# A change to a kernel

A Trainium2 kernel in Tile. Each change is traced through the code before it is run; then its result is given, and at the end why.

## The inputs

From the reference program:

~~~python
kernel_name = 'mk_conv_preact_d2_conv_nhwc96_b5f0bb'
~~~

The reference program's inputs, by name, type and shape:

~~~text
x: float32 [64, 56, 56, 96]
L0_conv_w_qkv: float32 [96, 288]
L0_conv_b_qkv: float32 [288]
L0_conv_rel_pos: float32 [3, 169]
L0_conv_w_out: float32 [96, 96]
L0_conv_b_out: float32 [96]
L1_conv_in_proj_w: float32 [384, 96]
L1_conv_conv_w: float32 [192, 1, 3, 3]
L1_conv_conv_b: float32 [192]
L1_conv_x_proj_weight: float32 [4, 38, 192]
L1_conv_dt_projs_weight: float32 [4, 192, 6]
L1_conv_dt_projs_bias: float32 [4, 192]
L1_conv_A_logs: float32 [768, 16]
L1_conv_Ds: float32 [768]
L1_conv_ln_gamma: float32 [192]
L1_conv_ln_beta: float32 [192]
L1_conv_out_proj_w: float32 [96, 192]
~~~

## The kernel

This version passes the check below.

~~~python
from contextlib import ExitStack
import concourse.bass as bass
import concourse.tile as tile
from concourse import mybir
from concourse._compat import with_exitstack
F32 = mybir.dt.float32
AF = mybir.ActivationFunctionType
ALU = mybir.AluOpType
AX = mybir.AxisListType
C = 96
HW = 56
L = HW * HW
TP, TJ = 112, 28
LJ = 7
WS, NW = 7, 8
WT = WS * WS
SL = 64
HEADS, HD = 3, 32
DI = 192
BLK = ((0, 128), (128, 64))
NS, DTR, KD = 16, 6, 4
XD = DTR + 2 * NS
GPB = 8
T = 784
NCH = L // T
LPC = T // HW
TB = ((0, 512), (512, T - 512))
HT = T // 2
GB = 2
PADW = HW + 2
RC = 8
CT = RC * HW
NRC = HW // RC
UNROLL = 2
@with_exitstack
def window_attention_then_selective_scan(ctx: ExitStack, tc: tile.TileContext, ins: dict, out: bass.AP):
    nc = tc.nc
    x = ins["x"]
    B = x.shape[0]
    ve, ac, gp, pe = nc.vector, nc.scalar, nc.gpsimd, nc.tensor
    const = ctx.enter_context(tc.tile_pool(name="const", bufs=1))
    img = ctx.enter_context(tc.tile_pool(name="img", bufs=1))
    att_p = ctx.enter_context(tc.tile_pool(name="att_p", bufs=2))
    lay = ctx.enter_context(tc.tile_pool(name="lay", bufs=2))
    scn = ctx.enter_context(tc.tile_pool(name="scn", bufs=2))
    dram = ctx.enter_context(tc.tile_pool(name="dram", bufs=2, space=bass.MemoryType.DRAM))
    ps_a = ctx.enter_context(tc.tile_pool(name="ps_a", bufs=2, space=bass.MemoryType.PSUM))
    ps_y = ctx.enter_context(tc.tile_pool(name="ps_y", bufs=1, space=bass.MemoryType.PSUM))
    ps_m = ctx.enter_context(tc.tile_pool(name="ps_m", bufs=2, space=bass.MemoryType.PSUM))
    queues = [nc.sync, nc.scalar]
    def load(name, rows=None):
        src = ins[name] if rows is None else ins[name][rows[0]:rows[0] + rows[1]]
        t = const.tile(list(src.shape), F32, name=f"c_{name}_{rows[0] if rows else 0}")
        queues[0].dma_start(out=t, in_=src)
        queues.reverse()
        return t
    ident = load("ident")
    group3 = load("group3")
    w_qkv = load("w_qkv")
    b_q = load("b_q")
    b_k = load("b_k")
    relb = load("relb")
    w_out = load("w_out")
    b_out = load("b_out")
    in_w = load("in_w")
    conv_w = [load("conv_w", r) for r in BLK]
    conv_b = [load("conv_b", r) for r in BLK]
    xp_w = [load("xp_w", r) for r in BLK]
    dt_w = load("dt_w")
    dt_b = [load("dt_b", r) for r in BLK]
    a_neg = load("a_log")
    d_skip = [load("d_skip", r) for r in BLK]
    gamma = [load("gamma", r) for r in BLK]
    beta = [load("beta", r) for r in BLK]
    out_w = [load("out_w", r) for r in BLK]
    ones = [load("ones", r) for r in ((0, 128), (0, 64))]
    spread = load("spread")
    gather = load("gather")
    sel_b = load("sel_b")
    sel_c = load("sel_c")
    b_v = const.tile([128, C], F32, name="b_v")
    nc.sync.dma_start(out=b_v, in_=ins["b_v"].partition_broadcast(128))
    eps = const.tile([128, 1], F32, name="eps")
    gp.memset(eps, 1e-5)
    ac.activation(a_neg, a_neg, AF.Exp)
    ve.tensor_scalar(a_neg, a_neg, -1.0, None, ALU.mult)
    d_sum = []
    for i, (_, n) in enumerate(BLK):
        t = const.tile([n, 1], F32, name=f"d_sum{i}")
        ve.tensor_reduce(t, d_skip[i], AX.X, ALU.add)
        d_sum.append(t)
    xn_w = [const.tile([C, NW, SL], F32, name=f"xn_w{i}") for i in range(2)]
    k_blk = const.tile([C, NW, HEADS, WT], F32, name="k_blk")
    att = [const.tile([128, 2, HEADS, 128], F32, name=f"att{i}") for i in range(2)]
    for t in (*xn_w, k_blk, *att):
        gp.memset(t, 0.0)
    turn = {"w": 0, "a": 0}
    def mm(rows, cols, name):
        t = ps_m.tile([128, 512], F32, tag="mm", name=name)
        return t[:rows, :cols]
    def groupnorm(xt):
        st = lay.tile([C, NRC, ve.BN_STATS_DIM], F32, name="gn_st")
        for r in range(NRC):
            ve.bn_stats(st[:, r, :], xt[:, r * CT:(r + 1) * CT])
        mv = lay.tile([C, ve.BN_AGGR_DIM], F32, name="gn_mv")
        ve.bn_aggr(mv, st)
        p1 = mm(C, 1, "gn_p1")
        pe.matmul(p1, group3, mv[:, 0:1], start=True, stop=True)
        gm = lay.tile([C, 1], F32, name="gn_gm")
        ve.tensor_copy(gm, p1)
        d2 = lay.tile([C, 1], F32, name="gn_d2")
        ve.tensor_tensor(d2, mv[:, 0:1], gm, ALU.subtract)
        ve.tensor_tensor(d2, d2, d2, ALU.mult)
        ve.tensor_tensor(d2, d2, mv[:, 1:2], ALU.add)
        p2 = mm(C, 1, "gn_p2")
        pe.matmul(p2, group3, d2, start=True, stop=True)
        rs = lay.tile([C, 1], F32, name="gn_rs")
        ac.activation(rs, p2, AF.Sqrt, bias=eps[:C])
        ve.reciprocal(rs, rs)
        return gm, rs
    def load_image(b):
        src = x[bass.ds(b, 1)].rearrange("o (p j) c -> p (o j) c", j=TJ)
        xt = img.tile([C, L], F32, tag="xt", name="xt", bufs=2)
        xt_j = xt.rearrange("c (p j) -> c j p", j=TJ)
        for j0 in range(0, TJ, LJ):
            xin = img.tile([TP, LJ, C], F32, tag="xin", name="xin", bufs=3)
            nc.sync.dma_start(out=xin, in_=src[:, j0:j0 + LJ])
            for a, n in ((0, 4), (4, LJ - 4)):
                ps = mm(C, n * TP, "x_t")
                for j in range(n):
                    pe.transpose(ps[:, j * TP:(j + 1) * TP], xin[:, a + j, :], ident[:TP, :TP])
                ac.copy(xt_j[:, j0 + a:j0 + a + n, :], ps.rearrange("c (j p) -> c j p", p=TP))
        return xt
    def attention(xt):
        gm, rs = groupnorm(xt)
        xt_v = xt.rearrange("c (i g j w) -> c g w i j", i=WS, g=NW, j=WS, w=NW)
        for g in range(NW):
            xw, kb = xn_w[turn["w"]], k_blk
            turn["w"] ^= 1
            for i in range(WS):
                ve.tensor_scalar(
                    xw[:, :, i * WS:(i + 1) * WS], xt_v[:, g, :, i, :], gm, rs, ALU.subtract, ALU.mult,
                )
            xwf = xw.rearrange("c w s -> c (w s)")
            pq = mm(C, 512, "pq")
            pe.matmul(pq, w_qkv[:, 0:C], xwf, start=True, stop=True)
            q = att_p.tile([C, NW, SL], F32, name="q")
            ve.tensor_scalar(q.rearrange("c w s -> c (w s)"), pq, b_q, HD ** -0.5, ALU.add, ALU.mult)
            pk = mm(C, 512, "pk")
            pe.matmul(pk, w_qkv[:, C:2 * C], xwf, start=True, stop=True)
            for h in range(HEADS):
                r = slice(h * HD, (h + 1) * HD)
                ac.activation(
                    kb[r, :, h, :], pk.rearrange("c (w s) -> c w s", s=SL)[r, :, :WT], AF.Identity, bias=b_k[r],
                )
            pv = mm(128, 4 * C, "pv")
            for p in range(4):
                pe.matmul(pv[:, p * C:(p + 1) * C], xwf[:, p * 128:(p + 1) * 128], w_qkv[:, 2 * C:],
                          start=True, stop=True)
            v = att_p.tile([128, 4, C], F32, name="v")
            ve.tensor_tensor(v, pv.rearrange("s (p c) -> s p c", c=C),
                             b_v.unsqueeze(1).to_broadcast([128, 4, C]), ALU.add)
            o_t = att_p.tile([C, 512], F32, tag="ow", name="o_t")
            for half in range(2):
                ps = mm(128, 2 * HEADS * WT, "sim")
                for p in range(2):
                    for w in range(2):
                        win = (half * 2 + p) * 2 + w
                        pe.matmul(
                            ps[w * SL:(w + 1) * SL, p * HEADS * WT:(p + 1) * HEADS * WT],
                            q[:, win, :], kb[:, win].rearrange("c h m -> c (h m)"), start=True, stop=True,
                        )
                s = att_p.tile([128, 2 * HEADS, WT], F32, name="s")
                sf = s.rearrange("n a m -> n (a m)")
                ve.tensor_tensor(
                    sf.rearrange("n (p a) -> n p a", p=2), ps.rearrange("n (p a) -> n p a", p=2),
                    relb.unsqueeze(1).to_broadcast([128, 2, HEADS * WT]), ALU.add,
                )
                mx = att_p.tile([128, 2 * HEADS], F32, name="mx")
                ve.tensor_reduce(mx, s, AX.X, ALU.max)
                ve.tensor_tensor(s, s, mx.unsqueeze(2).to_broadcast([128, 2 * HEADS, WT]), ALU.subtract)
                ac.activation(sf, sf, AF.Exp)
                rc = att_p.tile([128, 2 * HEADS], F32, name="rc")
                ve.tensor_reduce(rc, s, AX.X, ALU.add)
                ve.reciprocal(rc, rc)
                at = att[turn["a"]]
                turn["a"] ^= 1
                s4 = s.rearrange("n (p h) m -> n p h m", p=2)
                r4 = rc.rearrange("n (p h) -> n p h", p=2)
                for w in range(2):
                    r = slice(w * SL, (w + 1) * SL)
                    for p in range(2):
                        ve.tensor_tensor(
                            at[r, p, :, w * SL:w * SL + WT], s4[r, p],
                            r4[r, p].unsqueeze(2).to_broadcast([SL, HEADS, WT]), ALU.mult,
                        )
                po = mm(C, 256, "po")
                for p in range(2):
                    pt = mm(128, HEADS * 128, "att_t")
                    for h in range(HEADS):
                        pe.transpose(pt[:, h * 128:(h + 1) * 128], at[:, p, h, :], ident)
                    a_t = att_p.tile([128, HEADS, 128], F32, name="a_t")
                    ac.copy(a_t.rearrange("m h n -> m (h n)"), pt)
                    for h in range(HEADS):
                        pe.matmul(
                            po[h * HD:(h + 1) * HD, p * 128:(p + 1) * 128],
                            v[:, half * 2 + p, h * HD:(h + 1) * HD], a_t[:, h, :], start=True, stop=True,
                        )
                ac.copy(o_t[:, half * 256:(half + 1) * 256], po)
            pw = mm(C, 512, "pw")
            pe.matmul(pw, w_out, o_t, start=True, stop=True)
            res = att_p.tile([C, NW, SL], F32, tag="ow", name="res")
            ac.activation(res.rearrange("c w s -> c (w s)"), pw, AF.Identity, bias=b_out)
            for i in range(WS):
                gp.tensor_tensor(xt_v[:, g, :, i, :], xt_v[:, g, :, i, :],
                                 res[:, :, i * WS:(i + 1) * WS], ALU.add)
    def normed(xt, gm, rs, r):
        xn = lay.tile([C, CT], F32, name="xn")
        ve.tensor_scalar(xn, xt[:, r * CT:(r + 1) * CT], gm, rs, ALU.subtract, ALU.mult)
        return xn
    def conv_input(xt, gm, rs):
        pads = []
        for i, (_, n) in enumerate(BLK):
            pad = img.tile([n, PADW, PADW], F32, tag=f"y{i}", name=f"pad{i}")
            gp.memset(pad[:, 0, :], 0.0)
            gp.memset(pad[:, PADW - 1, :], 0.0)
            gp.memset(pad[:, 1:PADW - 1, 0:1], 0.0)
            gp.memset(pad[:, 1:PADW - 1, PADW - 1:PADW], 0.0)
            pads.append(pad)
        for r in range(NRC):
            xn = normed(xt, gm, rs, r)
            for i, (d0, n) in enumerate(BLK):
                ps = mm(n, CT, "xi")
                pe.matmul(ps, in_w[:, d0:d0 + n], xn, start=True, stop=True)
                ac.copy(pads[i][:, 1 + r * RC:1 + (r + 1) * RC, 1:1 + HW], ps.rearrange("d (h w) -> d h w", w=HW))
        us = []
        for i, (_, n) in enumerate(BLK):
            u = img.tile([n, HW, HW], F32, tag=f"u{i}", name=f"u{i}")
            for h0 in range(0, HW, HW // 2):
                o = u[:, h0:h0 + HW // 2, :]
                for tap in range(9):
                    src = pads[i][:, h0 + tap // 3:h0 + tap // 3 + HW // 2, tap % 3:tap % 3 + HW]
                    wt = conv_w[i][:, tap:tap + 1]
                    if tap == 0:
                        ve.tensor_scalar(o, src, wt, None, ALU.mult)
                    else:
                        ve.scalar_tensor_tensor(o, src, wt, o, ALU.mult, ALU.add)
                ac.activation(o, o, AF.Silu, bias=conv_b[i])
            us.append(u)
        return us
    def lines(t, k, c, first=0, count=LPC):
        l0 = c * LPC + first
        if k % 2 == 0:
            return t[:, l0:l0 + count, :]
        return t.rearrange("d h w -> d w h")[:, l0:l0 + count, :]
    def chunk_inputs(us, k, c):
        xd = scn.tile([XD, T], F32, name="xd", bufs=1)
        bc = scn.tile([128, T], F32, name="bc")
        cc = scn.tile([128, T], F32, name="cc")
        delta = [scn.tile([n, T], F32, name=f"delta{i}") for i, (_, n) in enumerate(BLK)]
        dud = dram.tile([DI, T], F32, name="dud")
        for s in range(2):
            cols = slice(s * HT, (s + 1) * HT)
            ps = mm(XD, HT, "xd_p")
            for i in range(2):
                pe.matmul(ps.rearrange("e (a b) -> e a b", b=HW), xp_w[i][:, k * XD:(k + 1) * XD],
                          lines(us[i], k, c, s * LPC // 2, LPC // 2), start=i == 0, stop=i == 1)
            ac.copy(xd[:, cols], ps)
            for sel, dst in ((sel_b, bc), (sel_c, cc)):
                pb = mm(128, HT, "bc_p")
                pe.matmul(pb, sel, xd[:, cols], start=True, stop=True)
                ac.copy(dst[:, cols], pb)
            for i, (d0, n) in enumerate(BLK):
                pd = mm(n, HT, "dt_p")
                pe.matmul(pd, dt_w[:, k * DI + d0:k * DI + d0 + n], xd[:, cols], start=True, stop=True)
                bias = dt_b[i][:, k:k + 1]
                t = scn.tile([128, HT], F32, name="sp_t", bufs=1)[:n]
                w = scn.tile([128, HT], F32, name="sp_w", bufs=1)[:n]
                dl = delta[i][:, cols]
                ac.activation(t, pd, AF.Abs, bias=bias)
                ac.activation(dl, pd, AF.Relu, bias=bias)
                ac.activation(t, t, AF.Exp, scale=-1.0)
                ve.tensor_scalar(w, t, 1.0, -1.0, ALU.add, ALU.add)
                gp.tensor_tensor(w, t, w, ALU.subtract)
                ac.activation(t, t, AF.Ln, bias=1.0)
                ve.tensor_tensor(dl, dl, w, ALU.add)
                ve.tensor_tensor(dl, dl, t, ALU.add)
        for i, (d0, n) in enumerate(BLK):
            du = scn.tile([128, T], F32, name="du", bufs=1)[:n]
            ve.tensor_tensor(du.rearrange("d (a b) -> d a b", b=HW), delta[i].rearrange("d (a b) -> d a b", b=HW),
                             lines(us[i], k, c), ALU.mult)
            nc.sync.dma_start(out=dud[d0:d0 + n], in_=du)
        return delta, bc, cc, dud
    def scan_chunk(us, ys, state, k, c, first, first_dir, delta, bc, cc, dud):
        back = k >= 2
        order = (lambda t: t[:, ::-1]) if back else (lambda t: t)
        for i, (d0, n) in enumerate(BLK):
            ng = n // GPB
            py = ps_y.tile([128, 1024], F32, name="py")
            dub = None
            for g in range(ng):
                if g % GB == 0:
                    dub = scn.tile([128, GB, T], F32, name="dub")
                    rows = dud[d0 + g * GPB:d0 + (g + GB) * GPB].rearrange("(g e) t -> e g t", e=GPB)
                    for e in range(GPB):
                        (nc.sync if e % 2 else nc.gpsimd).dma_start(
                            out=dub[e * NS:(e + 1) * NS], in_=rows[e].unsqueeze(0).to_broadcast([NS, GB, T]),
                        )
                col = d0 // GPB + g
                q = slice(g // 4 * 32, g // 4 * 32 + 32)
                pa = ps_a.tile([128, 1024], F32, name="pa")
                for t0, tn in TB:
                    pe.matmul(pa[:, t0:t0 + tn], spread[q, g % 4 * 128:(g % 4 + 1) * 128],
                              delta[i][q, t0:t0 + tn], start=True, stop=True)
                ac.activation(pa[:, :T], pa[:, :T], AF.Exp, scale=a_neg[:, k * (DI // GPB) + col:k * (DI // GPB) + col + 1])
                bu = scn.tile([128, T], F32, name="bu")
                ve.tensor_tensor(bu, dub[:, g % GB, :], bc, ALU.mult)
                h = scn.tile([128, T], F32, name="h")
                st = state[:, col:col + 1]
                ve.tensor_tensor_scan(order(h), order(pa[:, :T]), order(bu), 0.0 if first else st, ALU.mult, ALU.add)
                ac.copy(st, h[:, 0:1] if back else h[:, T - 1:T])
                hc = scn.tile([128, T], F32, name="hc")
                gp.tensor_tensor(hc, h, cc, ALU.mult)
                for t0, tn in TB:
                    pe.matmul(py[:n, t0:t0 + tn], gather[:, 120 - GPB * g:120 - GPB * g + n], hc[:, t0:t0 + tn],
                              start=g == 0, stop=g == ng - 1)
            y = lines(ys[i], k, c)
            pyv = py[:n, :T].rearrange("d (a b) -> d a b", b=HW)
            if first_dir:
                ve.scalar_tensor_tensor(y, lines(us[i], k, c), d_sum[i], pyv, ALU.mult, ALU.add)
            else:
                ve.tensor_tensor(y, y, pyv, ALU.add)
    def selective_scan(us):
        ys = [img.tile([n, HW, HW], F32, tag=f"y{i}", name=f"y{i}") for i, (_, n) in enumerate(BLK)]
        steps = []
        for kk, k in enumerate((0, 2, 1, 3)):
            cs = range(NCH) if k < 2 else range(NCH - 1, -1, -1)
            steps += [(k, c, n == 0, kk == 0) for n, c in enumerate(cs)]
        state = img.tile([128, DI // GPB], F32, tag="state", name="state", bufs=2)
        nxt = chunk_inputs(us, *steps[0][:2])
        for n, step in enumerate(steps):
            cur = nxt
            if n + 1 < len(steps):
                nxt = chunk_inputs(us, *steps[n + 1][:2])
            scan_chunk(us, ys, state, *step, *cur)
        return ys
    def finish(b, xt, gm, rs, ys):
        yf = [y.rearrange("d h w -> d (h w)") for y in ys]
        for r in range(NRC):
            cols = slice(r * CT, (r + 1) * CT)
            pm = mm(128, CT, "ln_m")
            for i in range(2):
                pe.matmul(pm, ones[0][:BLK[i][1]], yf[i][:, cols], start=i == 0, stop=i == 1)
            sq = [lay.tile([n, CT], F32, tag=f"sq{i}", name=f"sq{i}", bufs=1) for i, (_, n) in enumerate(BLK)]
            for i, (_, n) in enumerate(BLK):
                ve.tensor_tensor(yf[i][:, cols], yf[i][:, cols], pm[:n], ALU.subtract)
                ac.activation(sq[i], yf[i][:, cols], AF.Square)
            pv = mm(128, CT, "ln_v")
            for i in range(2):
                pe.matmul(pv, ones[0][:BLK[i][1]], sq[i], start=i == 0, stop=i == 1)
            rstd = lay.tile([128, CT], F32, name="rstd", bufs=1)
            ac.activation(rstd, pv, AF.Sqrt, bias=eps)
            ve.reciprocal(rstd, rstd)
            for i, (_, n) in enumerate(BLK):
                ve.tensor_tensor(yf[i][:, cols], yf[i][:, cols], rstd[:n], ALU.mult)
                ve.tensor_scalar(yf[i][:, cols], yf[i][:, cols], gamma[i], beta[i], ALU.mult, ALU.add)
        for r in range(NRC):
            cols = slice(r * CT, (r + 1) * CT)
            xn = normed(xt, gm, rs, r)
            for i, (d0, n) in enumerate(BLK):
                pz = mm(n, CT, "z")
                pe.matmul(pz, in_w[:, DI + d0:DI + d0 + n], xn, start=True, stop=True)
                sz = lay.tile([128, CT], F32, tag="sq0", name="sz", bufs=1)[:n]
                ac.activation(sz, pz, AF.Silu)
                ve.tensor_tensor(yf[i][:, cols], yf[i][:, cols], sz, ALU.mult)
        dst = out[bass.ds(b, 1)].rearrange("o (p j) c -> p (o j) c", j=TJ)
        tok = [t.rearrange("d (p j) -> d j p", j=TJ) for t in (*yf, xt)]
        rhs = (*out_w, ident[:C, :C])
        for g in range(TJ // 4):
            po = mm(TP, 4 * C, "o")
            for j in range(4):
                for m in range(3):
                    pe.matmul(po[:, j * C:(j + 1) * C], tok[m][:, 4 * g + j, :], rhs[m], start=m == 0, stop=m == 2)
            ot = lay.tile([TP, 4, C], F32, name="ot")
            ac.copy(ot.rearrange("p j c -> p (j c)"), po)
            nc.sync.dma_start(out=dst[:, 4 * g:4 * g + 4], in_=ot)
    def image(b):
        xt = load_image(b)
        attention(xt)
        gm, rs = groupnorm(xt)
        us = conv_input(xt, gm, rs)
        ys = selective_scan(us)
        finish(b, xt, gm, rs, ys)
    unroll = UNROLL if B % UNROLL == 0 else 1
    with tc.For_i(0, B // unroll, 1) as it:
        for n in range(unroll):
            image(it * unroll + n)
def _laid_out(a):
    import numpy as np
    f = np.float32
    n, m = np.divmod(np.arange(WT), WS)
    rel = (n[:, None] - n[None, :] + WS - 1) * (2 * WS - 1) + m[:, None] - m[None, :] + WS - 1
    relb = np.zeros((2, SL, HEADS, WT), f)
    relb[:, :WT] = a["L0_conv_rel_pos"][:, rel].transpose(1, 0, 2)
    dt_w = np.zeros((XD, KD, DI), f)
    dt_w[:DTR] = a["L1_conv_dt_projs_weight"].transpose(2, 0, 1)
    c128 = np.arange(128)
    spread = (c128[:, None, None] % 32 == np.arange(4)[None, :, None] * GPB + c128[None, None, :] // NS).astype(f)
    gather = (np.arange(248)[None, :] == 120 + c128[:, None] // NS).astype(f)
    pick = np.arange(XD)[:, None] - DTR == (c128 % NS)[None, :]
    pick_c = np.arange(XD)[:, None] - DTR - NS == (c128 % NS)[None, :]
    g3 = np.arange(C) // 3
    bq = a["L0_conv_b_qkv"]
    d = {
        "x": a["x"].reshape(-1, L, C),
        "w_qkv": a["L0_conv_w_qkv"],
        "b_q": bq[:C].reshape(C, 1),
        "b_k": bq[C:2 * C].reshape(C, 1),
        "b_v": bq[2 * C:],
        "relb": relb.reshape(128, HEADS * WT),
        "w_out": a["L0_conv_w_out"],
        "b_out": a["L0_conv_b_out"].reshape(C, 1),
        "in_w": a["L1_conv_in_proj_w"].T,
        "conv_w": a["L1_conv_conv_w"].reshape(DI, 9),
        "conv_b": a["L1_conv_conv_b"].reshape(DI, 1),
        "xp_w": a["L1_conv_x_proj_weight"].transpose(2, 0, 1).reshape(DI, KD * XD),
        "dt_w": dt_w.reshape(XD, KD * DI),
        "dt_b": a["L1_conv_dt_projs_bias"].T,
        "a_log": a["L1_conv_A_logs"].reshape(-1, 128).T,
        "d_skip": a["L1_conv_Ds"].reshape(KD, DI).T,
        "gamma": a["L1_conv_ln_gamma"].reshape(DI, 1),
        "beta": a["L1_conv_ln_beta"].reshape(DI, 1),
        "out_w": a["L1_conv_out_proj_w"].T,
        "ident": np.eye(128, dtype=f),
        "group3": (g3[:, None] == g3[None, :]).astype(f) / f(3),
        "ones": np.full((128, 128), f(1) / f(DI), f),
        "spread": spread.reshape(128, 4 * 128),
        "gather": gather,
        "sel_b": pick.astype(f),
        "sel_c": pick_c.astype(f),
    }
    return {k: np.ascontiguousarray(v) for k, v in d.items()}
def kernel(**inputs):
    import numpy as np
    import concourse.bacc as bacc
    from concourse.bass_utils import run_bass_kernel_spmd as run
    shape = inputs["x"].shape
    laid = _laid_out({k: np.asarray(v) for k, v in inputs.items()})
    nc = bacc.Bacc("TRN2", target_bir_lowering=False, num_devices=1)
    arrays = {f"in_{k}_dram": v for k, v in laid.items()}
    aps = {k: nc.dram_tensor(f"in_{k}_dram", v.shape, F32, kind="ExternalInput").ap() for k, v in laid.items()}
    out = nc.dram_tensor("out_0_dram", laid["x"].shape, F32, kind="ExternalOutput").ap()
    with tile.TileContext(nc) as tc:
        window_attention_then_selective_scan(tc, aps, out)
    r = run(nc, [arrays], core_ids=[0])
    return r.results[0]["out_0_dram"].reshape(shape)
~~~

## The check

Each version is built for the chip and then run in the instruction-level simulator with its race detector on. The run must end, and the outputs must be finite and agree with the reference within bounds. A version can fail by a data race, a semaphore race, a deadlock, NaN or inf, wrong values, a read of memory that it has not written, or a refusal by the build. The simulator fills memory that was never written with NaN and refuses most reads of bytes that still belong to an earlier tile. Tile gives a tile its slot at its first write; tiles of one tag take their slots in the order in which the code first writes them, while other ready work may be reordered; a deadlock over slots is found when the kernel is built. The race detector takes semaphore waits and drains, with what follows from them, as order. Queue order serves between TensorE's matmuls and transposes, except in the row-tile case below; on another engine it does not order a compute instruction's write after an earlier compute instruction's read, whatever the distance. It also counts as data races, when nothing orders them, two engines on one PSUM bank and 32-partition quadrant, reads included; two matmuls from different row tiles of one tiling mode into one bank and quadrant; and two Pool instructions in which different Q7 cores both read or both write the same 16 partitions, the cores being counted from each operand's start partition. A wait on an engine's compute instruction covers its earlier compute instructions. Most reads of SBUF or PSUM bytes last written under another tensor's name are refused, padding included.

## Change 1, to the kernel above

~~~diff
--- before.py
+++ after.py
@@ -17,20 +17,18 @@
 SL = 64
 HEADS, HD = 3, 32
 DI = 192
-BLK = ((0, 128), (128, 64))
+BLK = ((0, 96), (96, 96))
 NS, DTR, KD = 16, 6, 4
-XD = DTR + 2 * NS
-GPB = 8
-T = 784
-NCH = L // T
-LPC = T // HW
-TB = ((0, 512), (512, T - 512))
-HT = T // 2
-GB = 2
+XD = 96
+DB = 96
+GPB = 16
+NH = 2
+NSH = NS // NH
+LPC = 8
+T = LPC * HW
+NCH = HW // LPC
+GB = 3
 PADW = HW + 2
-RC = 8
-CT = RC * HW
-NRC = HW // RC
 UNROLL = 2
 @with_exitstack
 def window_attention_then_selective_scan(ctx: ExitStack, tc: tile.TileContext, ins: dict, out: bass.AP):
@@ -45,7 +43,7 @@
     scn = ctx.enter_context(tc.tile_pool(name="scn", bufs=2))
     dram = ctx.enter_context(tc.tile_pool(name="dram", bufs=2, space=bass.MemoryType.DRAM))
     ps_a = ctx.enter_context(tc.tile_pool(name="ps_a", bufs=2, space=bass.MemoryType.PSUM))
-    ps_y = ctx.enter_context(tc.tile_pool(name="ps_y", bufs=1, space=bass.MemoryType.PSUM))
+    ps_y = ctx.enter_context(tc.tile_pool(name="ps_y", bufs=2, space=bass.MemoryType.PSUM))
     ps_m = ctx.enter_context(tc.tile_pool(name="ps_m", bufs=2, space=bass.MemoryType.PSUM))
     queues = [nc.sync, nc.scalar]
     def load(name, rows=None):
@@ -73,7 +71,7 @@
     gamma = [load("gamma", r) for r in BLK]
     beta = [load("beta", r) for r in BLK]
     out_w = [load("out_w", r) for r in BLK]
-    ones = [load("ones", r) for r in ((0, 128), (0, 64))]
+    ones = load("ones")
     spread = load("spread")
     gather = load("gather")
     sel_b = load("sel_b")
@@ -99,9 +97,9 @@
         t = ps_m.tile([128, 512], F32, tag="mm", name=name)
         return t[:rows, :cols]
     def groupnorm(xt):
-        st = lay.tile([C, NRC, ve.BN_STATS_DIM], F32, name="gn_st")
-        for r in range(NRC):
-            ve.bn_stats(st[:, r, :], xt[:, r * CT:(r + 1) * CT])
+        st = lay.tile([C, NCH, ve.BN_STATS_DIM], F32, name="gn_st")
+        for r in range(NCH):
+            ve.bn_stats(st[:, r, :], xt[:, r * T:(r + 1) * T])
         mv = lay.tile([C, ve.BN_AGGR_DIM], F32, name="gn_mv")
         ve.bn_aggr(mv, st)
         p1 = mm(C, 1, "gn_p1")
@@ -215,8 +213,8 @@
                 gp.tensor_tensor(xt_v[:, g, :, i, :], xt_v[:, g, :, i, :],
                                  res[:, :, i * WS:(i + 1) * WS], ALU.add)
     def normed(xt, gm, rs, r):
-        xn = lay.tile([C, CT], F32, name="xn")
-        ve.tensor_scalar(xn, xt[:, r * CT:(r + 1) * CT], gm, rs, ALU.subtract, ALU.mult)
+        xn = lay.tile([C, T], F32, name="xn")
+        ve.tensor_scalar(xn, xt[:, r * T:(r + 1) * T], gm, rs, ALU.subtract, ALU.mult)
         return xn
     def conv_input(xt, gm, rs):
         pads = []
@@ -227,12 +225,12 @@
             gp.memset(pad[:, 1:PADW - 1, 0:1], 0.0)
             gp.memset(pad[:, 1:PADW - 1, PADW - 1:PADW], 0.0)
             pads.append(pad)
-        for r in range(NRC):
+        for r in range(NCH):
             xn = normed(xt, gm, rs, r)
             for i, (d0, n) in enumerate(BLK):
-                ps = mm(n, CT, "xi")
+                ps = mm(n, T, "xi")
                 pe.matmul(ps, in_w[:, d0:d0 + n], xn, start=True, stop=True)
-                ac.copy(pads[i][:, 1 + r * RC:1 + (r + 1) * RC, 1:1 + HW], ps.rearrange("d (h w) -> d h w", w=HW))
+                ac.copy(pads[i][:, 1 + r * LPC:1 + (r + 1) * LPC, 1:1 + HW], ps.rearrange("d (h w) -> d h w", w=HW))
         us = []
         for i, (_, n) in enumerate(BLK):
             u = img.tile([n, HW, HW], F32, tag=f"u{i}", name=f"u{i}")
@@ -248,45 +246,42 @@
                 ac.activation(o, o, AF.Silu, bias=conv_b[i])
             us.append(u)
         return us
-    def lines(t, k, c, first=0, count=LPC):
-        l0 = c * LPC + first
-        if k % 2 == 0:
-            return t[:, l0:l0 + count, :]
-        return t.rearrange("d h w -> d w h")[:, l0:l0 + count, :]
+    def lines(t, k, c):
+        t = t if k % 2 == 0 else t.rearrange("d h w -> d w h")
+        return t[:, c * LPC:(c + 1) * LPC, :]
     def chunk_inputs(us, k, c):
-        xd = scn.tile([XD, T], F32, name="xd", bufs=1)
-        bc = scn.tile([128, T], F32, name="bc")
-        cc = scn.tile([128, T], F32, name="cc")
+        bc = scn.tile([128, NH, T], F32, name="bc")
+        cc = scn.tile([128, NH, T], F32, name="cc")
         delta = [scn.tile([n, T], F32, name=f"delta{i}") for i, (_, n) in enumerate(BLK)]
         dud = dram.tile([DI, T], F32, name="dud")
-        for s in range(2):
-            cols = slice(s * HT, (s + 1) * HT)
-            ps = mm(XD, HT, "xd_p")
-            for i in range(2):
-                pe.matmul(ps.rearrange("e (a b) -> e a b", b=HW), xp_w[i][:, k * XD:(k + 1) * XD],
-                          lines(us[i], k, c, s * LPC // 2, LPC // 2), start=i == 0, stop=i == 1)
-            ac.copy(xd[:, cols], ps)
-            for sel, dst in ((sel_b, bc), (sel_c, cc)):
-                pb = mm(128, HT, "bc_p")
-                pe.matmul(pb, sel, xd[:, cols], start=True, stop=True)
-                ac.copy(dst[:, cols], pb)
-            for i, (d0, n) in enumerate(BLK):
-                pd = mm(n, HT, "dt_p")
-                pe.matmul(pd, dt_w[:, k * DI + d0:k * DI + d0 + n], xd[:, cols], start=True, stop=True)
-                bias = dt_b[i][:, k:k + 1]
-                t = scn.tile([128, HT], F32, name="sp_t", bufs=1)[:n]
-                w = scn.tile([128, HT], F32, name="sp_w", bufs=1)[:n]
-                dl = delta[i][:, cols]
-                ac.activation(t, pd, AF.Abs, bias=bias)
-                ac.activation(dl, pd, AF.Relu, bias=bias)
-                ac.activation(t, t, AF.Exp, scale=-1.0)
-                ve.tensor_scalar(w, t, 1.0, -1.0, ALU.add, ALU.add)
-                gp.tensor_tensor(w, t, w, ALU.subtract)
-                ac.activation(t, t, AF.Ln, bias=1.0)
-                ve.tensor_tensor(dl, dl, w, ALU.add)
-                ve.tensor_tensor(dl, dl, t, ALU.add)
+        xd = scn.tile([XD, T], F32, name="xd")
+        ps = mm(XD, T, "xd_p")
+        for i in range(2):
+            pe.matmul(ps.rearrange("e (a b) -> e a b", b=HW), xp_w[i][:, k * XD:(k + 1) * XD],
+                      lines(us[i], k, c), start=i == 0, stop=i == 1)
+        ac.copy(xd, ps)
+        for sel, dst in ((sel_b, bc), (sel_c, cc)):
+            for hf in range(NH):
+                pb = mm(128, T, "bc_p")
+                pe.matmul(pb, sel[:, hf * 128:(hf + 1) * 128], xd, start=True, stop=True)
+                ac.copy(dst[:, hf, :], pb)
         for i, (d0, n) in enumerate(BLK):
-            du = scn.tile([128, T], F32, name="du", bufs=1)[:n]
+            pd = mm(n, T, "dt_p")
+            pe.matmul(pd, dt_w[:, k * DI + d0:k * DI + d0 + n], xd, start=True, stop=True)
+            bias = dt_b[i][:, k:k + 1]
+            t = scn.tile([n, T], F32, name="sp_t")
+            w = scn.tile([n, T], F32, name="sp_w")
+            dl = delta[i]
+            ac.activation(t, pd, AF.Abs, bias=bias)
+            ac.activation(dl, pd, AF.Relu, bias=bias)
+            ac.activation(t, t, AF.Exp, scale=-1.0)
+            ve.tensor_scalar(w, t, 1.0, -1.0, ALU.add, ALU.add)
+            gp.tensor_tensor(w, t, w, ALU.subtract)
+            ac.activation(t, t, AF.Ln, bias=1.0)
+            ve.tensor_tensor(dl, dl, w, ALU.add)
+            ve.tensor_tensor(dl, dl, t, ALU.add)
+        for i, (d0, n) in enumerate(BLK):
+            du = scn.tile([n, T], F32, name="du")
             ve.tensor_tensor(du.rearrange("d (a b) -> d a b", b=HW), delta[i].rearrange("d (a b) -> d a b", b=HW),
                              lines(us[i], k, c), ALU.mult)
             nc.sync.dma_start(out=dud[d0:d0 + n], in_=du)
@@ -296,36 +291,35 @@
         order = (lambda t: t[:, ::-1]) if back else (lambda t: t)
         for i, (d0, n) in enumerate(BLK):
             ng = n // GPB
-            py = ps_y.tile([128, 1024], F32, name="py")
+            py = ps_y.tile([128, 512], F32, name="py")[:n, :T]
             dub = None
             for g in range(ng):
                 if g % GB == 0:
                     dub = scn.tile([128, GB, T], F32, name="dub")
                     rows = dud[d0 + g * GPB:d0 + (g + GB) * GPB].rearrange("(g e) t -> e g t", e=GPB)
-                    for e in range(GPB):
-                        (nc.sync if e % 2 else nc.gpsimd).dma_start(
-                            out=dub[e * NS:(e + 1) * NS], in_=rows[e].unsqueeze(0).to_broadcast([NS, GB, T]),
-                        )
-                col = d0 // GPB + g
-                q = slice(g // 4 * 32, g // 4 * 32 + 32)
-                pa = ps_a.tile([128, 1024], F32, name="pa")
-                for t0, tn in TB:
-                    pe.matmul(pa[:, t0:t0 + tn], spread[q, g % 4 * 128:(g % 4 + 1) * 128],
-                              delta[i][q, t0:t0 + tn], start=True, stop=True)
-                ac.activation(pa[:, :T], pa[:, :T], AF.Exp, scale=a_neg[:, k * (DI // GPB) + col:k * (DI // GPB) + col + 1])
-                bu = scn.tile([128, T], F32, name="bu")
-                ve.tensor_tensor(bu, dub[:, g % GB, :], bc, ALU.mult)
-                h = scn.tile([128, T], F32, name="h")
-                st = state[:, col:col + 1]
-                ve.tensor_tensor_scan(order(h), order(pa[:, :T]), order(bu), 0.0 if first else st, ALU.mult, ALU.add)
-                ac.copy(st, h[:, 0:1] if back else h[:, T - 1:T])
-                hc = scn.tile([128, T], F32, name="hc")
-                gp.tensor_tensor(hc, h, cc, ALU.mult)
-                for t0, tn in TB:
-                    pe.matmul(py[:n, t0:t0 + tn], gather[:, 120 - GPB * g:120 - GPB * g + n], hc[:, t0:t0 + tn],
-                              start=g == 0, stop=g == ng - 1)
+                    for n8 in range(NSH):
+                        nc.sync.dma_start(out=dub[n8 * GPB:(n8 + 1) * GPB], in_=rows)
+                pa = ps_a.tile([128, 512], F32, name="pa")[:, :T]
+                pe.matmul(pa, spread[:, g * 128:(g + 1) * 128], delta[i], start=True, stop=True)
+                ea = ps_a.tile([128, 512], F32, name="ea")[:, :T]
+                bu = scn.tile([128, T], F32, name="bu", bufs=1)
+                du = dub[:, g % GB, :]
+                col = (d0 // GPB + g) * NH
+                for hf, e_t, b_t in ((0, ea, bu), (1, pa, du)):
+                    a_col = k * (DI // GPB) * NH + col + hf
+                    ac.activation(e_t, pa, AF.Exp, scale=a_neg[:, a_col:a_col + 1])
+                    ve.tensor_tensor(b_t, du, bc[:, hf, :], ALU.mult)
+                for hf, e_t, b_t in ((1, pa, du), (0, ea, bu)):
+                    h = scn.tile([128, T], F32, name="h", bufs=3)
+                    st = state[:, col + hf:col + hf + 1]
+                    ve.tensor_tensor_scan(order(h), order(e_t), order(b_t), 0.0 if first else st,
+                                          ALU.mult, ALU.add)
+                    ac.copy(st, h[:, 0:1] if back else h[:, T - 1:T])
+                    gp.tensor_tensor(h, h, cc[:, hf, :], ALU.mult)
+                    pe.matmul(py, gather[:, DB - GPB * (g + 1):2 * DB - GPB * (g + 1)], h,
+                              start=g == 0 and hf == 1, stop=g == ng - 1 and hf == 0)
             y = lines(ys[i], k, c)
-            pyv = py[:n, :T].rearrange("d (a b) -> d a b", b=HW)
+            pyv = py.rearrange("d (a b) -> d a b", b=HW)
             if first_dir:
                 ve.scalar_tensor_tensor(y, lines(us[i], k, c), d_sum[i], pyv, ALU.mult, ALU.add)
             else:
@@ -336,7 +330,7 @@
         for kk, k in enumerate((0, 2, 1, 3)):
             cs = range(NCH) if k < 2 else range(NCH - 1, -1, -1)
             steps += [(k, c, n == 0, kk == 0) for n, c in enumerate(cs)]
-        state = img.tile([128, DI // GPB], F32, tag="state", name="state", bufs=2)
+        state = img.tile([128, DI // GPB * NH], F32, tag="state", name="state", bufs=2)
         nxt = chunk_inputs(us, *steps[0][:2])
         for n, step in enumerate(steps):
             cur = nxt
@@ -346,31 +340,31 @@
         return ys
     def finish(b, xt, gm, rs, ys):
         yf = [y.rearrange("d h w -> d (h w)") for y in ys]
-        for r in range(NRC):
-            cols = slice(r * CT, (r + 1) * CT)
-            pm = mm(128, CT, "ln_m")
+        for r in range(NCH):
+            cols = slice(r * T, (r + 1) * T)
+            pm = mm(DB, T, "ln_m")
             for i in range(2):
-                pe.matmul(pm, ones[0][:BLK[i][1]], yf[i][:, cols], start=i == 0, stop=i == 1)
-            sq = [lay.tile([n, CT], F32, tag=f"sq{i}", name=f"sq{i}", bufs=1) for i, (_, n) in enumerate(BLK)]
+                pe.matmul(pm, ones, yf[i][:, cols], start=i == 0, stop=i == 1)
+            sq = [lay.tile([n, T], F32, tag=f"sq{i}", name=f"sq{i}", bufs=1) for i, (_, n) in enumerate(BLK)]
             for i, (_, n) in enumerate(BLK):
-                ve.tensor_tensor(yf[i][:, cols], yf[i][:, cols], pm[:n], ALU.subtract)
+                ve.tensor_tensor(yf[i][:, cols], yf[i][:, cols], pm, ALU.subtract)
                 ac.activation(sq[i], yf[i][:, cols], AF.Square)
-            pv = mm(128, CT, "ln_v")
+            pv = mm(DB, T, "ln_v")
             for i in range(2):
-                pe.matmul(pv, ones[0][:BLK[i][1]], sq[i], start=i == 0, stop=i == 1)
-            rstd = lay.tile([128, CT], F32, name="rstd", bufs=1)
-            ac.activation(rstd, pv, AF.Sqrt, bias=eps)
+                pe.matmul(pv, ones, sq[i], start=i == 0, stop=i == 1)
+            rstd = lay.tile([DB, T], F32, name="rstd", bufs=1)
+            ac.activation(rstd, pv, AF.Sqrt, bias=eps[:DB])
             ve.reciprocal(rstd, rstd)
             for i, (_, n) in enumerate(BLK):
-                ve.tensor_tensor(yf[i][:, cols], yf[i][:, cols], rstd[:n], ALU.mult)
+                ve.tensor_tensor(yf[i][:, cols], yf[i][:, cols], rstd, ALU.mult)
                 ve.tensor_scalar(yf[i][:, cols], yf[i][:, cols], gamma[i], beta[i], ALU.mult, ALU.add)
-        for r in range(NRC):
-            cols = slice(r * CT, (r + 1) * CT)
+        for r in range(NCH):
+            cols = slice(r * T, (r + 1) * T)
             xn = normed(xt, gm, rs, r)
             for i, (d0, n) in enumerate(BLK):
-                pz = mm(n, CT, "z")
+                pz = mm(n, T, "z")
                 pe.matmul(pz, in_w[:, DI + d0:DI + d0 + n], xn, start=True, stop=True)
-                sz = lay.tile([128, CT], F32, tag="sq0", name="sz", bufs=1)[:n]
+                sz = lay.tile([n, T], F32, tag="sq0", name="sz", bufs=1)
                 ac.activation(sz, pz, AF.Silu)
                 ve.tensor_tensor(yf[i][:, cols], yf[i][:, cols], sz, ALU.mult)
         dst = out[bass.ds(b, 1)].rearrange("o (p j) c -> p (o j) c", j=TJ)
@@ -402,13 +396,16 @@
     rel = (n[:, None] - n[None, :] + WS - 1) * (2 * WS - 1) + m[:, None] - m[None, :] + WS - 1
     relb = np.zeros((2, SL, HEADS, WT), f)
     relb[:, :WT] = a["L0_conv_rel_pos"][:, rel].transpose(1, 0, 2)
+    xp_w = np.zeros((DI, KD, XD), f)
+    xp_w[:, :, :DTR + 2 * NS] = a["L1_conv_x_proj_weight"].transpose(2, 0, 1)
     dt_w = np.zeros((XD, KD, DI), f)
     dt_w[:DTR] = a["L1_conv_dt_projs_weight"].transpose(2, 0, 1)
     c128 = np.arange(128)
-    spread = (c128[:, None, None] % 32 == np.arange(4)[None, :, None] * GPB + c128[None, None, :] // NS).astype(f)
-    gather = (np.arange(248)[None, :] == 120 + c128[:, None] // NS).astype(f)
-    pick = np.arange(XD)[:, None] - DTR == (c128 % NS)[None, :]
-    pick_c = np.arange(XD)[:, None] - DTR - NS == (c128 % NS)[None, :]
+    d96 = np.arange(DB)
+    spread = (d96[:, None, None] == np.arange(DB // GPB)[None, :, None] * GPB + c128[None, None, :] % GPB).astype(f)
+    gather = (np.arange(2 * DB - GPB)[None, :] == DB - GPB + c128[:, None] % GPB).astype(f)
+    state = np.arange(NH)[:, None] * NSH + c128 // GPB
+    pick = np.arange(XD)[:, None, None] - DTR
     g3 = np.arange(C) // 3
     bq = a["L0_conv_b_qkv"]
     d = {
@@ -423,21 +420,21 @@
         "in_w": a["L1_conv_in_proj_w"].T,
         "conv_w": a["L1_conv_conv_w"].reshape(DI, 9),
         "conv_b": a["L1_conv_conv_b"].reshape(DI, 1),
-        "xp_w": a["L1_conv_x_proj_weight"].transpose(2, 0, 1).reshape(DI, KD * XD),
+        "xp_w": xp_w.reshape(DI, KD * XD),
         "dt_w": dt_w.reshape(XD, KD * DI),
         "dt_b": a["L1_conv_dt_projs_bias"].T,
-        "a_log": a["L1_conv_A_logs"].reshape(-1, 128).T,
+        "a_log": a["L1_conv_A_logs"].reshape(-1, GPB, NH, NSH).transpose(3, 1, 0, 2).reshape(128, -1),
         "d_skip": a["L1_conv_Ds"].reshape(KD, DI).T,
         "gamma": a["L1_conv_ln_gamma"].reshape(DI, 1),
         "beta": a["L1_conv_ln_beta"].reshape(DI, 1),
         "out_w": a["L1_conv_out_proj_w"].T,
         "ident": np.eye(128, dtype=f),
         "group3": (g3[:, None] == g3[None, :]).astype(f) / f(3),
-        "ones": np.full((128, 128), f(1) / f(DI), f),
-        "spread": spread.reshape(128, 4 * 128),
+        "ones": np.full((DB, DB), f(1) / f(DI), f),
+        "spread": spread.reshape(DB, -1),
         "gather": gather,
-        "sel_b": pick.astype(f),
-        "sel_c": pick_c.astype(f),
+        "sel_b": (pick == state).astype(f).reshape(XD, -1),
+        "sel_c": (pick - NS == state).astype(f).reshape(XD, -1),
     }
     return {k: np.ascontiguousarray(v) for k, v in d.items()}
 def kernel(**inputs):
~~~

### Trace

**Step 1. The hunks in order.**
- Constants: `BLK` becomes two blocks of 96, `XD` 96, `GPB` 16, `NH` 2, `NSH` 8, `LPC` 8, `T` 448, `NCH` 7, `GB` 3. `TB`, `HT`, `RC`, `CT`, `NRC` go.
- `ps_y` takes two slots, and `ones` becomes one tile.
- `groupnorm`, `normed`, `conv_input`: renames to `NCH`, `T`, `LPC`.
- `lines` loses `first` and `count`.
- `chunk_inputs`: no half loop; `bc` and `cc` become [128, 2, 448]; `xd`, `sp_t`, `sp_w`, `du` have two slots.
- `scan_chunk`: new partition order, tag `ea`, `bu` with one slot, `h` with three, in-place products, no `hc`.
- `state` is [128, 24]. `finish` uses 96-row statistics.
- `_laid_out`: new `xp_w`, `a_log`, `spread`, `gather`, `sel_b`, `sel_c`, `ones`.

**Step 2. Dropped names and row ranges.** Does anything still use a removed constant? `load_image` and `attention` never did; `finish` and `groupnorm` now use `T` and `NCH`. 7 × 448 = 3136 = L, so the same spans as the old `CT` loops are covered. Row loads are 0..95 and 96..191, which cover DI = 192.

**Step 3. PSUM.** `pa` and `ea` are [128, 512] fp32, one bank each with two slots: 4 banks. `py` takes 2 and `mm` takes 2. The total is 8 of 8. Every matmul writes 448 columns at most in the changed code, inside one bank. It fits exactly.

**Step 4. SBUF.** New `scn`: `bc` 7168, `cc` 7168, two deltas 7168, `xd`, `sp_t`, `sp_w`, `du` 3584 each, `dub` 10752, `bu` 1792, `h` 5376: 53760 bytes. The old sum was 65856 (`xd` 3136, `bc` and `cc` 12544, deltas 12544, `sp_*` 3136, `du` 3136, `dub` 12544, then `bu`, `h`, `hc` 18816). Constants grow: `xp_w` by 1856, `spread` by 1024, selectors by 1024, less `ones` 128 and `gather` 288. That is about 3 KB up against 12 KB down, so space shrinks.

**Step 5. Projection padding.** Can the 96-row `xd` carry garbage? `xp_w[:, :, :DTR + 2 * NS]` fills 38 columns of a zero array, so rows 38..95 of `xd` are exact zeros written by `ac.copy(xd, ps)`. `dt_w` and both selectors are zero on those rows too: the largest selected index is 6 + 16 + 15 = 37. `xp_w[i][:, k * XD:(k + 1) * XD]` ends at 384 for k = 3, matching `reshape(DI, KD * XD)`.

**Step 6. Selector layout.** `state[hf, p]` = hf·8 + p // 16. `pick` is [96,1,1], so the comparison is [96,2,128], flattened to column hf·128 + p. The slice `sel[:, hf * 128:(hf + 1) * 128]` therefore gives partition p the B or C row of state hf·8 + p // 16. Partition 0 half 1 takes state 8; partition 127 half 1 takes state 15.

**Step 7. Decay columns.** `reshape(-1, GPB, NH, NSH)` indexes [group, e, hf, n8]; the transpose gives row n8·16 + e and column group·2 + hf. The kernel uses `k * 12 * 2 + (d0 // 16 + g) * 2 + hf`. For k=0, i=0, g=0: 0 and 1. For k=1, i=1, g=2: 24 + 16 = 40, group 20. Last: 72 + 22 + 1 = 95 of 96. State and channel agree with step 6.

**Step 8. Spread and broadcast.** `spread[d, g, p]` is 1 where d = 16g + p % 16, so `pa` holds delta of channel 16g + e on all eight p // 16 bands. Contraction is 96 against `delta[i]` [96, 448], shapes agreeing. For g=0 and g=3, `rows` spans 48 DRAM rows as [16, 3, 448], and each `n8` DMA writes `dub[n8 * 16:(n8 + 1) * 16]`, so all 128 partitions are written. At block 1, g=3 the rows are 144..191, the end of `dud`. The DMAs that filled `dud` are tracked as producers of that DRAM tile. Leading dims are 16 on both sides; no partition step sits in a later dim.

**Step 9. In-place use of `pa` and `dub`.** Is an input destroyed early? First loop, half 0: `ea` = exp(a0·pa) and `bu` = du·bc0. Half 1: `pa` = exp(a1·pa) over itself and `du` = du·bc1 over itself. Half 1 is last to need the originals, so the values are right. The write after an earlier read is on the same engine (ACT for `pa`, DVE for `du`), where queue order alone would not serve. Tile records WAR dependencies by tile access and emits their waits, so the order is a tracked one. `du` slices of different g are disjoint.

**Step 10. Scan operands.** `order(e_t)` reads PSUM, `order(b_t)` SBUF: one PSUM tensor input, as the Trainium skill requires of VectorE. All operands start at partition 0. ACT and DVE touch `pa` and `ea` banks through tracked dependencies, and PE's next `pa` goes to a slot whose release follows the scan. The initial `st` column is 2·(d0 // 16 + g) + hf, at most 23 of 24, written by `ac.copy(st, ...)` on each direction's first chunk before it is read.

**Step 11. `h` in place.** `ac.copy` reads the end column, then GpSimd overwrites `h` with h·C. Could the state pick up the product? The copy is traced first and the overwrite depends on it. Pool sees SBUF only, each core reading and writing its own partitions.

**Step 12. Gather and accumulation.** The ones lie at j = 80 + p % 16. The slice starts at 80 − 16g: g=0 gives 80..175 of 176, g=2 gives 48..143, g=5 gives 0..95. Output row is 16g + p % 16, the eight bands summing over states. `start` falls on g=0, hf=1, which the second loop visits first; `stop` on g=5, hf=0, its last. Twelve matmuls share one `py` bank with no other group in it, and the first flag clears the bits.

**Step 13. Slots and deadlock.** `chunk_inputs` for n+1 precedes the scan of n: two live sets of `bc`, `cc`, deltas and `dud`, with two slots each for `bc`, `cc` and the deltas. A third set is written after scan n has been traced. `bu` with one slot: its last reader is the half-0 scan of the same g, which needs `ea`, `bu`, an `h` and, unless `first`, `st`. Three `h` slots drain through Pool and PE. No later first write is needed by an earlier reader.

**Step 14. `finish`.** `ones` is [96, 96] of 1/192, and two 96-row contractions give the 192-channel mean on 96 rows. `eps[:DB]` and `rstd` match. `sz` reuses tag `sq0` in the same shape. `out_w` blocks are 96 rows each against `yf[i]`.

**Step 15. Weighing.** No fault was found. The riskiest new access is the overwrite of `dub` and `pa` while half 0 reads the originals; it closes on the order of `for hf, e_t, b_t in ((0, ea, bu), (1, pa, du))` with Tile's tracked WAR. The remaining doubt is PSUM at exactly eight banks, which fits. The forecast is that the version passes.

Verdict before the run: it passes the check (chance of passing: 90 in 100).

### Result

The version passed the check.

## Why change 1 passed

A near version was refused by the build:

~~~text
ValueError: Not enough space for pool "scn" with 73.5 kb per partition, max_allocated=0 in MemoryType.SB. There was 62.40625 kb per partition left
  Pool allocated at kernel.py:48
  line 463, in kernel: window_attention_then_selective_scan(tc, aps, out)
~~~

From that version to this one (the hunks that bear on the fault; 8 others are left out):

~~~diff
--- before.py
+++ after.py
@@ -25,14 +25,9 @@
 NH = 2
 NSH = NS // NH
-T = 784
-NCH = L // T
-LPC = T // HW
-TB = ((0, 512), (512, T - 512))
-HT = T // 2
-GB = 2
+LPC = 8
+T = LPC * HW
+NCH = HW // LPC
+GB = 3
 PADW = HW + 2
-RC = 8
-CT = RC * HW
-NRC = HW // RC
 UNROLL = 2
 @with_exitstack
@@ -262,34 +255,32 @@
         delta = [scn.tile([n, T], F32, name=f"delta{i}") for i, (_, n) in enumerate(BLK)]
         dud = dram.tile([DI, T], F32, name="dud")
-        for s in range(2):
-            cols = slice(s * HT, (s + 1) * HT)
-            xd = scn.tile([XD, HT], F32, name="xd")
-            ps = mm(XD, HT, "xd_p")
-            for i in range(2):
-                pe.matmul(ps.rearrange("e (a b) -> e a b", b=HW), xp_w[i][:, k * XD:(k + 1) * XD],
-                          lines(us[i], k, c, s * LPC // 2, LPC // 2), start=i == 0, stop=i == 1)
-            ac.copy(xd, ps)
-            for sel, dst in ((sel_b, bc), (sel_c, cc)):
-                for hf in range(NH):
-                    pb = mm(128, HT, "bc_p")
-                    pe.matmul(pb, sel[:, hf * 128:(hf + 1) * 128], xd, start=True, stop=True)
-                    ac.copy(dst[:, hf, cols], pb)
-            for i, (d0, n) in enumerate(BLK):
-                pd = mm(n, HT, "dt_p")
-                pe.matmul(pd, dt_w[:, k * DI + d0:k * DI + d0 + n], xd, start=True, stop=True)
-                bias = dt_b[i][:, k:k + 1]
-                t = scn.tile([n, HT], F32, name="sp_t", bufs=1)
-                w = scn.tile([n, HT], F32, name="sp_w", bufs=1)
-                dl = delta[i][:, cols]
-                ac.activation(t, pd, AF.Abs, bias=bias)
-                ac.activation(dl, pd, AF.Relu, bias=bias)
-                ac.activation(t, t, AF.Exp, scale=-1.0)
-                ve.tensor_scalar(w, t, 1.0, -1.0, ALU.add, ALU.add)
-                gp.tensor_tensor(w, t, w, ALU.subtract)
-                ac.activation(t, t, AF.Ln, bias=1.0)
-                ve.tensor_tensor(dl, dl, w, ALU.add)
-                ve.tensor_tensor(dl, dl, t, ALU.add)
+        xd = scn.tile([XD, T], F32, name="xd")
+        ps = mm(XD, T, "xd_p")
+        for i in range(2):
+            pe.matmul(ps.rearrange("e (a b) -> e a b", b=HW), xp_w[i][:, k * XD:(k + 1) * XD],
+                      lines(us[i], k, c), start=i == 0, stop=i == 1)
+        ac.copy(xd, ps)
+        for sel, dst in ((sel_b, bc), (sel_c, cc)):
+            for hf in range(NH):
+                pb = mm(128, T, "bc_p")
+                pe.matmul(pb, sel[:, hf * 128:(hf + 1) * 128], xd, start=True, stop=True)
+                ac.copy(dst[:, hf, :], pb)
         for i, (d0, n) in enumerate(BLK):
-            du = scn.tile([n, T], F32, name="du", bufs=1)
+            pd = mm(n, T, "dt_p")
+            pe.matmul(pd, dt_w[:, k * DI + d0:k * DI + d0 + n], xd, start=True, stop=True)
+            bias = dt_b[i][:, k:k + 1]
+            t = scn.tile([n, T], F32, name="sp_t")
+            w = scn.tile([n, T], F32, name="sp_w")
+            dl = delta[i]
+            ac.activation(t, pd, AF.Abs, bias=bias)
+            ac.activation(dl, pd, AF.Relu, bias=bias)
+            ac.activation(t, t, AF.Exp, scale=-1.0)
+            ve.tensor_scalar(w, t, 1.0, -1.0, ALU.add, ALU.add)
+            gp.tensor_tensor(w, t, w, ALU.subtract)
+            ac.activation(t, t, AF.Ln, bias=1.0)
+            ve.tensor_tensor(dl, dl, w, ALU.add)
+            ve.tensor_tensor(dl, dl, t, ALU.add)
+        for i, (d0, n) in enumerate(BLK):
+            du = scn.tile([n, T], F32, name="du")
             ve.tensor_tensor(du.rearrange("d (a b) -> d a b", b=HW), delta[i].rearrange("d (a b) -> d a b", b=HW),
                              lines(us[i], k, c), ALU.mult)
@@ -309,28 +300,25 @@
                     for n8 in range(NSH):
                         nc.sync.dma_start(out=dub[n8 * GPB:(n8 + 1) * GPB], in_=rows)
-                pa = ps_a.tile([128, 1024], F32, name="pa")
-                for t0, tn in TB:
-                    pe.matmul(pa[:, t0:t0 + tn], spread[:, g * 128:(g + 1) * 128], delta[i][:, t0:t0 + tn],
-                              start=True, stop=True)
-                ea = ps_a.tile([128, 1024], F32, name="ea")
-                bu = scn.tile([128, T], F32, name="bu")
+                pa = ps_a.tile([128, 512], F32, name="pa")[:, :T]
+                pe.matmul(pa, spread[:, g * 128:(g + 1) * 128], delta[i], start=True, stop=True)
+                ea = ps_a.tile([128, 512], F32, name="ea")[:, :T]
+                bu = scn.tile([128, T], F32, name="bu", bufs=1)
                 du = dub[:, g % GB, :]
                 col = (d0 // GPB + g) * NH
                 for hf, e_t, b_t in ((0, ea, bu), (1, pa, du)):
                     a_col = k * (DI // GPB) * NH + col + hf
-                    ac.activation(e_t[:, :T], pa[:, :T], AF.Exp, scale=a_neg[:, a_col:a_col + 1])
+                    ac.activation(e_t, pa, AF.Exp, scale=a_neg[:, a_col:a_col + 1])
                     ve.tensor_tensor(b_t, du, bc[:, hf, :], ALU.mult)
                 for hf, e_t, b_t in ((1, pa, du), (0, ea, bu)):
                     h = scn.tile([128, T], F32, name="h", bufs=3)
                     st = state[:, col + hf:col + hf + 1]
-                    ve.tensor_tensor_scan(order(h), order(e_t[:, :T]), order(b_t), 0.0 if first else st,
+                    ve.tensor_tensor_scan(order(h), order(e_t), order(b_t), 0.0 if first else st,
                                           ALU.mult, ALU.add)
                     ac.copy(st, h[:, 0:1] if back else h[:, T - 1:T])
                     gp.tensor_tensor(h, h, cc[:, hf, :], ALU.mult)
-                    for t0, tn in TB:
-                        pe.matmul(py[:n, t0:t0 + tn], gather[:, DB - GPB * (g + 1):2 * DB - GPB * (g + 1)],
-                                  h[:, t0:t0 + tn], start=g == 0 and hf == 1, stop=g == ng - 1 and hf == 0)
+                    pe.matmul(py, gather[:, DB - GPB * (g + 1):2 * DB - GPB * (g + 1)], h,
+                              start=g == 0 and hf == 1, stop=g == ng - 1 and hf == 0)
             y = lines(ys[i], k, c)
-            pyv = py[:n, :T].rearrange("d (a b) -> d a b", b=HW)
+            pyv = py.rearrange("d (a b) -> d a b", b=HW)
             if first_dir:
                 ve.scalar_tensor_tensor(y, lines(us[i], k, c), d_sum[i], pyv, ALU.mult, ALU.add)
~~~

The easiest place to break was the per-partition space of pool `scn`. Splitting the 16 states into `NH = 2` halves doubles `bc` and `cc`, which now hold `[128, NH, T]` in two slots. The deciding rule comes from the message: a pool that needs more than what is left is refused.

In the near version `T = 784`. There `bc`, `cc`, the two deltas together and `dub` (`GB = 2`) each took 12544 bytes, `h` took 9408, `bu` 6272, and `xd`, `du` and the `sp_t`/`sp_w` pair 3136 each. That is 75264 bytes, exactly the message's 73.5 kb, against 62.40625 kb left (63904 bytes).

`LPC = 8` with `T = LPC * HW` makes a row 448 elements, or 1792 bytes. `bc`, `cc` and the deltas drop to 7168 each, `h` to 5376, and `bu` with `bufs=1` to 1792. `dub` falls only to 10752, because `GB = 3`. The extra slots and full-chunk width put `xd`, `sp_t`, `sp_w` and `du` at 3584 each. The sum is 53760 bytes, 52.5 kb, so it fits with about 9.9 kb over if the space left is unchanged, which the same 448-wide `lay` tiles suggest. The shorter row alone is enough: a second `bu` slot would give 55552.

On a chip. No chip run of this version is shown, and a pass in the simulator leaves that open.

The trace in hindsight. The forecast was right. Step 4 decided the risk that the near version met: its 53760 bytes for the new `scn` and 65856 for the old recount exactly, as do its constants (a net 3488 bytes up). It compared with the passing kernel and did not know the space left; the message supplies that. Step 15 names the in-place `dub` and `pa` overwrite as riskiest and PSUM at eight banks as the remaining doubt; the near version broke on SBUF instead. The pass settles both doubts for the build and the simulator. Steps 9 and 10 rest on Tile's tracked dependencies, which the printed code does not show line by line.

To carry over. When a change doubles a tile's free size by adding a halves dimension, add up every tag of its pool as slots times row bytes; shortening the chunk length shrinks all of those tags together and can outweigh the extra slots.
